# A change to a kernel

A Trainium2 kernel in raw Bass. Each change is traced through the code before it is run; then its result is given, and at the end why.

## The kernel

This version passes the check below. Parts that the changes do not touch are left out, as marked.

~~~python
import math
from contextlib import ExitStack
import concourse.bass as bass
from concourse import mybir
ALU = mybir.AluOpType
ACT = mybir.ActivationFunctionType
AXIS_FREE = mybir.AxisListType.X
F32 = mybir.dt.float32
F16 = mybir.dt.float16
BF16 = mybir.dt.bfloat16
I32 = mybir.dt.int32
I8 = mybir.dt.int8
REDUCE_MAX = bass.bass_isa.ReduceOp.max
P = 128
F = 256
FC = F // P
H = 4
DH = F // H
DV = DH + 1
PAIRS = H // 2
CHUNK = 256
KT = CHUNK // P
QG = 512
QT = QG // P
CLIP = 10.0
SCALE = float(DH) ** -0.5
RAW_CLIP = CLIP / SCALE
EXP_BIAS = CLIP - 6 * math.log(2.0)
SOURCE_BIAS = 12 * math.log(2.0)
# ... lines 30 to 36 stand in the diff
        return ctx.enter_context(nc.sbuf_tensor(f"{phase}_{name}", shape, dt))
    def ps(name, shape, dt):
        return ctx.enter_context(nc.psum_tensor(f"{phase}_{name}", shape, dt))
    def sem(name):
        return ctx.enter_context(nc.semaphore(f"{phase}_{name}"))
    return sb, ps, sem
def hold(engine, semaphore, value, held):
    engine.wait_ge(semaphore, value)
    engine.sem_inc(held, 1)
class Scratch:
    def __init__(self, nc, B, N):
        NT = N // P
        self.q = nc.dram_tensor("q_split", [B, PAIRS, 2, P, N], F16, kind="Internal")
        self.k = nc.dram_tensor("k_split", [B, PAIRS, 2, P, N], F16, kind="Internal")
        self.v = nc.dram_tensor("v_split", [B, H, P, NT * 2 * DV], F16, kind="Internal")
        self.edge_mask = nc.dram_tensor("edge_mask_16", [P, NT, N], BF16, kind="Internal")
        self.ctx = nc.dram_tensor("context", [B, N, F], F32, kind="Internal")
        self.x1 = nc.dram_tensor("x_layer1", [B, N, F], F32, kind="Internal")
        self.v1 = nc.dram_tensor("v1_ones", [B, H, P, NT * DV], F32, kind="Internal")
        self.e = nc.dram_tensor("edge_terms", [B, P, NT * 2 * H], F32, kind="Internal")
        self.src = nc.dram_tensor("src_rows", [B * H * NT, P], F32, kind="Internal")
        self.factors = nc.dram_tensor("factors", [B, H, P, FACTORS * NT], F32, kind="Internal")
class Constants:
    def __init__(self, nc, ctx):
        sb, ps, sem = allocators(nc, ctx, "const")
        self.ident = sb("ident", [P, P], F32)
        self.ident16 = sb("ident16", [P, P], BF16)
        self.woT = sb("woT", [P, FC, F], F32)
        self.w1 = sb("w1", [P, FC, F + 2 * H], F32)
        self.bo = sb("bo", [P, F], F32)
# ... lines 67 to 71 left out
        self.source_bias = sb("source_bias", [P, 1], F32)
    def for_layer0(self, nc, ctx, N):
        sb, ps, sem = allocators(nc, ctx, "layer0")
# ... lines 75 to 81 left out
    def for_layer1(self, nc, ctx, N):
        sb, ps, sem = allocators(nc, ctx, "layer1")
        self.edge_mask = sb("edge_mask", [P, N // P, N], BF16)
        self.no_edge = sb("no_edge", [P, N], BF16)
def prepare_weights(nc, c, w):
    with ExitStack() as ctx:
        sb, ps, sem = allocators(nc, ctx, "weights")
        raw = sb("raw_weights", [P, 4, FC, F], F32)
        a_rows = sb("a_rows", [P, 2, DH], F32)
        product = sb("product", [P, 2, FC * H, DH], F32)
# ... lines 92 to 100 left out
        sp_held = sem("sp_held")
        block = ctx.enter_context(nc.Block())
        @block.sync
        def _(sp):
            for m, name in enumerate(("Wq", "Wk", "Wv", "Wo")):
                sp.dma_start(raw[:, m], w[name].rearrange("(c p) f -> p c f", p=P)).then_inc(raw_loaded, DMA)
            sp.dma_start(c.w1[:, :, 0:F], w["W"].rearrange("(c p) f -> p c f", p=P)).then_inc(w1_loaded, DMA)
            sp.dma_start(a_rows[:].rearrange("p s d -> p (s d)"), w["a"].partition_broadcast(P)).then_inc(w1_loaded, DMA)
            for dst, name in ((c.bv, "bv"), (c.bo, "bo"), (c.gamma, "gamma"), (c.beta, "beta")):
                sp.dma_start(dst[:], w[name].partition_broadcast(P)).then_inc(rows_loaded, DMA)
            with nc.allow_non_contiguous_dma(reason="two small bias columns"):
                for dst, name in ((c.bq, "bq"), (c.bk, "bk")):
                    sp.dma_start(dst[:], w[name].rearrange("(c p) -> p c", p=P)).then_inc(rows_loaded, DMA)
            hold(sp, rows_loaded, 6 * DMA, sp_held)
        @block.gpsimd
        def _(pool):
# ... lines 117 to 128 left out
        def _(pe):
            pe.wait_ge(raw_loaded, 4 * DMA)
            pe.wait_ge(ident_ready, 1)
            for m in range(4):
                for oc in range(FC):
                    for fc in range(FC):
                        mm = nc.tensor.transpose(turned[m][:, fc, oc * P:(oc + 1) * P],
                                                 raw[:, m, oc, fc * P:(fc + 1) * P], c.ident[:])
                mm.then_inc(turned_ready, 1)
        @block.scalar
        def _(act):
            for m, dst in enumerate((c.wqT, c.wkT, c.wvT, c.woT)):
                act.wait_ge(turned_ready, m + 1)
                nc.scalar.copy(dst[:], turned[m][:]).then_inc(copied, 1)
            act.wait_ge(copied, 4)
        @block.vector
        def _(dve):
# ... lines 146 to 160 left out
def project_layer0(nc, c, s, x, adj, B, N):
    NT = N // P
    STEP = 512
# ... lines 164 to 171 left out
    STEPS = N // STEP
    assert STEPS % 2 == 0
    with ExitStack() as ctx:
        sb, ps, sem = allocators(nc, ctx, "project")
# ... lines 176 to 193 left out
        low_ready = sem("low_ready")
# ... lines 195 to 206 left out
        sp_held = sem("sp_held")
# ... lines 208 to 363 left out
def attend_layer0(nc, c, s, B, N):
    NQ, NCH = N // QG, N // CHUNK
    HEAD_UNITS = NQ * NCH
    BODY_UNITS = 2 * HEAD_UNITS
    PAIR_COUNT = B * PAIRS
    UNITS = BODY_UNITS * PAIR_COUNT
    GROUPS = 2 * NQ
    NT = N // P
# ... lines 372 to 376 left out
    with ExitStack() as ctx:
        sb, ps, sem = allocators(nc, ctx, "attend0")
# ... lines 379 to 381 left out
        values = [sb(f"values{i}", [P, NT, 2, DV], F16) for i in range(2)]
        probs = [sb(f"probs{i}", [P, KT, QG], F32) for i in range(P_RING)]
        rest = [sb(f"rest{i}", [P, KT, QG], F16) for i in range(P_RING)]
        sums = [sb(f"sums{i}", [P, NCH * QT, DV], F32) for i in range(2)]
        inverse = [sb(f"inverse{i}", [P, NCH * QT], F32) for i in range(2)]
        scaled = sb("scaled", [P, NCH * QT, DH], F32)
# ... lines 388 to 400 left out
        inverse_ready = sem("inverse_ready")
        group_free = sem("group_free")
        pool_step = sem("pool_step")
        context_ready = sem("context_ready")
        context_stored = [sem(f"context_stored{i}") for i in range(2)]
        sp_held = sem("sp_held")
        block = ctx.enter_context(nc.Block())
        LEVELS = NCH.bit_length() - 1
        assert NCH == 1 << LEVELS and LEVELS >= 1
        def unit(u):
            return u // HEAD_UNITS, u % HEAD_UNITS // NCH, u % NCH
        POOL_UNITS = [u % 2 == 1 for u in range(BODY_UNITS)]
# ... lines 413 to 568 left out
        def _(pool):
# ... lines 570 to 611 left out
            FIRST_STEP = NCH - LEVELS - 1
# ... lines 613 to 617 left out
def finish_layer0(nc, c, s, x, B, N):
    NT = N // P
    TILES = NT // 2
    CHUNKS = TILES // 2
    V1 = F + 2 * H
    with ExitStack() as ctx:
        sb, ps, sem = allocators(nc, ctx, "finish0")
# ... lines 625 to 631 left out
        stats = sb("stats", [P, TILES, 6], F32)
        moments = sb("moments", [P, 2, TILES, 2], F32)
        var_eps = sb("var_eps", [P, 2, TILES], F32)
        rstd = sb("rstd", [P, 2, TILES], F32)
# ... lines 636 to 646 left out
        dve_step = sem("dve_step")
        moments_ready = sem("moments_ready")
        pool_step = sem("pool_step")
        held = sem("held")
        rstd_ready = sem("rstd_ready")
# ... lines 652 to 657 left out
        stored = [sem(f"stored{i}") for i in range(2)]
        sp_held = sem("sp_held")
# ... lines 660 to 725 left out
        def _(pe):
            def front(b, i):
# ... lines 728 to 737 left out
                def project(k):
                    pe.wait_ge(turned_copied, CHUNKS * half + k + 1)
                    pe.wait_ge(added, CHUNKS * half + (k - 1 if k >= 2 else 0))
                    for t in range(2):
                        for fc in range(FC):
                            mm = nc.tensor.matmul(o_ps[k % 2][:, t, :], contextT[k % 2][:, fc, t, :],
# ... lines 744 to 750 left out
            def back(b, i):
                half = 2 * b + i
                pe.wait_ge(out_ready, half + 1)
                for k in range(CHUNKS):
                    if k >= 2:
                        pe.wait_ge(out_copied, CHUNKS * half + k - 1)
                    for fc in range(FC):
                        for t in range(2):
                            mm = nc.tensor.transpose(out_turn_ps[k % 2][:, fc, t, :],
                                                     x_out[i][:, 2 * k + t, fc * P:(fc + 1) * P], c.ident[:])
                    mm.then_inc(out_turned, 1)
                for t in range(TILES):
                    pe.wait_ge(out_copied, CHUNKS * half + t // 2 + 1)
                    pe.wait_ge(v1_ready, TILES * half + (t - 1 if t >= 2 else 0))
                    for fc in range(FC):
                        mm = nc.tensor.matmul(v1_ps[t % 2][:, 0:V1], outT[i][:, t // 2, fc, t % 2, :],
# ... lines 767 to 779 left out
        def _(act):
            def front(b, i):
                half = 2 * b + i
                for k in range(CHUNKS):
                    count = CHUNKS * half + k
                    act.wait_ge(turned, count + 1)
                    if not (isinstance(count, int) and count < 2):
                        act.wait_ge(projected, count - 1)
                    nc.scalar.copy(contextT[k % 2][:], turn_ps[k % 2][:]).then_inc(turned_copied, 1)
            def back(b, i):
# ... lines 790 to 793 left out
                if not (isinstance(b, int) and b == 0):
                    act.wait_ge(stored[i], STORES * DMA * b)
# ... lines 796 to 812 left out
        def _(dve):
            with dve.Fori(0, B) as b:
                for i in range(2):
                    half = 2 * b + i
                    X, G = x_in[i], x_out[i]
                    dve.wait_ge(biased, half + 1)
                    for k in range(CHUNKS):
                        dve.wait_ge(projected, CHUNKS * half + k + 1)
                        nc.vector.tensor_tensor(X[:, 2 * k:2 * k + 2, :], o_ps[k % 2][:], X[:, 2 * k:2 * k + 2, :],
                                                ALU.add).then_inc(added, 1)
                    dve.wait_ge(added, CHUNKS * (half + 1))
                    for norm in range(2):
                        source = (X, G)[norm]
                        for t in range(TILES):
                            last = nc.vector.bn_stats(stats[:, t, :], source[:, t, :])
                        last.then_inc(dve_step, 1)
# ... lines 829 to 831 left out
                        last.then_inc(moments_ready, 1)
                        dve.wait_ge(moments_ready, 2 * half + norm + 1)
                        if norm == 0:
# ... lines 835 to 838 left out
                            last.then_inc(dve_step, 1)
                            dve.wait_ge(dve_step, 4 * half + 2)
                            dve.wait_ge(rstd_ready, 2 * half + 1)
# ... lines 842 to 845 left out
                            last.then_inc(dve_step, 1)
                            dve.wait_ge(dve_step, 4 * half + 3)
                        else:
                            dve.wait_ge(rstd_ready, 2 * half + 2)
                            for t in range(TILES):
                                last = nc.vector.tensor_scalar(G[:, t, :], G[:, t, :], moments[:, 1, t, 0:1],
                                                               rstd[:, 1, t:t + 1], ALU.subtract, ALU.mult)
                            last.then_inc(out_ready, 1)
def prepare_layer1(nc, c, s, B, N):
    NT = N // P
    COLS = B * H * NT
    BLOCKS = COLS // P
    MM = 512
    with ExitStack() as ctx:
        sb, ps, sem = allocators(nc, ctx, "prepare1")
# ... lines 861 to 868 left out
        exponents = sb("exponents", [P, 2, B, H, NT], F32)
        factors = sb("factors", [P, B, H, FACTORS, NT], F32)
        rows = sb("src_rows_sb", [P, BLOCKS, P], F32)
        ones = sb("ones16", [P, P], BF16)
        rows_ps = ps("rows_ps", [P, BLOCKS, P], F32)
        degree = ps("degree", [P, N], F32)
        loaded = sem("edge_loaded")
        highest_ready = sem("highest_ready")
        top_ready = sem("top_ready")
        src_ready = sem("src_ready")
# ... lines 879 to 884 stand in the diff
        rows_copied = sem("rows_copied")
        no_edge_ready = sem("no_edge_ready")
        stored = sem("stored")
        sp_held = sem("sp_held")
        block = ctx.enter_context(nc.Block())
        @block.sync
        def _(sp):
            sp.dma_start(edge[:].rearrange("p b t e -> p b (t e)"), s.e[:, :, :].rearrange("b p w -> p b w")
                         ).then_inc(loaded, DMA)
# ... lines 894 to 900 stand in the diff
            hold(sp, stored, (B + 1) * DMA, sp_held)
        @block.gpsimd
        def _(pool):
# ... lines 904 to 909 left out
        def _(pe):
            pe.wait_ge(ones_ready, 1)
            for j in range(NT):
                for q in range(N // MM):
                    mm = nc.tensor.matmul(degree[:, q * MM:(q + 1) * MM], ones[:],
                                          c.edge_mask[:, j, q * MM:(q + 1) * MM], start=j == 0, stop=j == NT - 1)
            mm.then_inc(degree_ready, 1)
            pe.wait_ge(src_ready, 1)
            for k in range(BLOCKS):
                mm = nc.tensor.transpose(rows_ps[:, k, :],
                                         src[:].rearrange("p b h t -> p (b h t)")[:, k * P:(k + 1) * P], c.ident[:])
            mm.then_inc(rows_ready, 1)
        @block.scalar
        def _(act):
# ... lines 924 to 931 stand in the diff
        @block.vector
        def _(dve):
            dve.wait_ge(loaded, DMA)
            dst = edge[:, :, :, H:2 * H].rearrange("p b t h -> p b h t")
            for b in range(B):
                last = nc.vector.tensor_reduce(highest[:, b], dst[:, b], AXIS_FREE, ALU.max)
            last.then_inc(highest_ready, 1)
            for b in range(B):
# ... lines 940 to 946 stand in the diff
                at = top[:, b].unsqueeze(2).to_broadcast([P, H, NT])
                nc.vector.tensor_tensor(d[:, b], dst[:, b], at, ALU.subtract)
                last = nc.vector.tensor_tensor(total[:, b], src[:, b], at, ALU.add)
            last.then_inc(dve_step, 1)
            dve.wait_ge(dve_step, 1)
            nc.vector.tensor_scalar(small[:], total[:], SLOPE, None, ALU.mult).then_inc(dve_step, 1)
            dve.wait_ge(dve_step, 2)
            nc.vector.tensor_tensor(largest[:], total[:], small[:], ALU.max).then_inc(dve_step, 1)
# ... lines 955 to 960 stand in the diff
def attend_layer1(nc, c, s, out, B, N):
    NT = N // P
    TH = NT // 2
    W = N // 2
    GROUPS = 2 * H
# ... lines 966 to 1002 stand in the diff
        split_part = sem("split_part")
        total_part = sem("total_part")
# ... lines 1005 to 1020 stand in the diff
        held = sem("held")
        rstd_ready = sem("rstd_ready")
        shift_ready = sem("shift_ready")
        normed = sem("normed")
        stored = sem("out_stored")
        sp_held = sem("sp_held")
        block = ctx.enter_context(nc.Block())
        def wrapped(b, u):
# ... lines 1029 to 1038 stand in the diff
                i = h % 2
                head = H * b + h
                bb, hh = (b, h) if h < H else (b + 1, h - H)
                if not (isinstance(head, int) and head < 2):
                    hold(sp, steep_ready, 2 * NT * (head - 1), sp_held)
                    hold(sp, split_ready, head - 1, sp_held)
                    hold(sp, sums_scaled, 2 + 2 * (head - 1), sp_held)
                at = s.src[bass.ds(head * NT, NT), :].rearrange("t p -> (t p)").partition_broadcast(P)
                sp.dma_start(src_row[i][:], at).then_inc(loaded[i], DMA)
                at = s.factors[bass.ds(bb, 1), hh].rearrange("o p w -> (o p) w")
                sp.dma_start(factors[i][:].rearrange("p k t -> p (k t)"), at).then_inc(loaded[i], DMA)
                at = s.v1[bass.ds(bb, 1), hh].rearrange("o p w -> (o p) w")
                sp.dma_start(values[i][:].rearrange("p t d -> p (t d)"), at).then_inc(loaded[i], DMA)
            def half_of(t, b, k):
                return t[bass.ds(b, 1), k * TH * P:(k + 1) * TH * P, :].rearrange("o (t p) f -> p (o t) f", p=P)
            def load_x1(b, k):
                sp.dma_start(x1[:], half_of(s.x1, b, k)).then_inc(x1_loaded, DMA)
            def finish_batch(b, last):
                for k in range(2):
                    hold(sp, moments_ready, 2 * b + k + 1, sp_held)
                    if k == 0:
                        load_x1(b, 1)
# ... lines 1061 to 1067 stand in the diff
                load_head(0, h + 1)
            with sp.Fori(1, B - 1) as b:
                load_head(b, 1)
                finish_batch(b - 1, last=False)
                for h in range(1, H):
                    load_head(b, h + 1)
            load_head(B - 1, 1)
            finish_batch(B - 2, last=False)
# ... lines 1076 to 1087 stand in the diff
                v = values[i]
                def multiply(k):
                    if k == 0:
# ... lines 1091 to 1116 stand in the diff
                    nc.gpsimd.tensor_copy(total_high[i][:], total[:, 0]).then_inc(total_part, 1)
# ... lines 1118 to 1225 stand in the diff
                h, half, j = place(u)
                if half == 0 and j == 0:
                    act.wait_ge(loaded[h % 2], 3 * DMA * (H // 2 * b + h // 2 + 1))
# ... lines 1229 to 1259 stand in the diff
                edges = c.edge_mask[:, j, half * W:(half + 1) * W]
# ... lines 1261 to 1343 stand in the diff
    with ExitStack() as ctx:
        c = Constants(nc, ctx)
        with ExitStack() as layer0:
            c.for_layer0(nc, layer0, N)
# ... lines 1348 to 1354 left out
_WEIGHTS = {"Wq": "L0_gnn_Wq", "bq": "L0_gnn_bq", "Wk": "L0_gnn_Wk", "bk": "L0_gnn_bk", "Wv": "L0_gnn_Wv",
            "bv": "L0_gnn_bv", "Wo": "L0_gnn_Wo", "bo": "L0_gnn_bo", "gamma": "L0_gnn_gamma",
            "beta": "L0_gnn_beta", "W": "L1_gnn_W", "a": "L1_gnn_a"}
def kernel(**inputs):
# ... lines 1359 to 1363 left out
    for name in ("x", "adj", *_WEIGHTS.values()):
# ... lines 1365 to 1371 left out
~~~

## The check

Each version is built for the chip and then run in the instruction-level simulator with its race detector on. The run must end, and the outputs must be finite and agree with the reference within bounds. A version can fail by a data race, a semaphore race, a deadlock, NaN or inf, wrong values, a read of memory that it has not written, or a refusal by the build. The simulator fills memory that was never written with NaN and refuses most reads of bytes that still belong to an earlier tile.

## Change 1, to the kernel above

~~~diff
--- before.py
+++ after.py
@@ -30,7 +30,9 @@
 EPS = 1e-5
 SLOPE = 0.2
 STEEP = 2.0 ** 100
-FACTORS = 5
+FACTORS = 6
+STEEP_DST = 3
+TARGET = 4
 DMA = 16
 def allocators(nc, ctx, phase):
     def sb(name, shape, dt):
@@ -879,6 +881,7 @@
         dve_step = sem("dve_step")
         exponents_ready = sem("exponents_ready")
         exp_ready = sem("exp_ready")
+        negated = sem("negated")
         ones_ready = sem("ones_ready")
         degree_ready = sem("degree_ready")
         rows_ready = sem("rows_ready")
@@ -894,7 +897,7 @@
             hold(sp, rows_copied, 1, sp_held)
             width = min(P, COLS)
             sp.dma_start(s.src[:, :].rearrange("(k p) w -> p k w", p=width), rows[0:width]).then_inc(stored, DMA)
-            hold(sp, exp_ready, 4, sp_held)
+            hold(sp, negated, 1, sp_held)
             for b in range(B):
                 sp.dma_start(s.factors[b].rearrange("h p w -> p h w"),
                              factors[:, b].rearrange("p h k t -> p h (k t)")).then_inc(stored, DMA)
@@ -924,8 +927,9 @@
             act.wait_ge(rows_ready, 1)
             nc.scalar.copy(rows[:], rows_ps[:]).then_inc(rows_copied, 1)
             act.wait_ge(exponents_ready, 1)
-            for k, source, scale, bias in ((0, d[:], 1.0, c.source_bias[:]), (1, d[:], SLOPE, c.source_bias[:]),
-                                           (3, exponents[:, 0], 1.0, 0.0), (4, exponents[:, 1], 1.0, 0.0)):
+            for k, source, scale, bias in ((0, d[:], 1.0, c.source_bias[:]), (2, d[:], SLOPE, c.source_bias[:]),
+                                           (TARGET, exponents[:, 0], 1.0, 0.0),
+                                           (TARGET + 1, exponents[:, 1], 1.0, 0.0)):
                 nc.scalar.activation(factors[:, :, :, k, :].rearrange("p b h t -> p (b h) t"),
                                      source.rearrange("p b h t -> p (b h) t"), ACT.Exp, bias=bias, scale=scale
                                      ).then_inc(exp_ready, 1)
@@ -940,7 +944,7 @@
                 last = nc.vector.tensor_copy(src[:, b], edge[:, b, :, 0:H].rearrange("p t h -> p h t"))
             last.then_inc(src_ready, 1)
             for b in range(B):
-                last = nc.vector.tensor_scalar(factors[:, b, :, 2, :], dst[:, b], STEEP, None, ALU.mult)
+                last = nc.vector.tensor_scalar(factors[:, b, :, STEEP_DST, :], dst[:, b], STEEP, None, ALU.mult)
             dve.wait_ge(top_ready, 1)
             dve.wait_ge(src_ready, 1)
             for b in range(B):
@@ -955,6 +959,10 @@
             dve.wait_ge(dve_step, 3)
             nc.vector.tensor_tensor(exponents[:, 0], total[:], largest[:], ALU.subtract)
             nc.vector.tensor_tensor(exponents[:, 1], small[:], largest[:], ALU.subtract).then_inc(exponents_ready, 1)
+            dve.wait_ge(exp_ready, 4)
+            nc.vector.tensor_scalar(factors[:, :, :, 1, :].rearrange("p b h t -> p (b h) t"),
+                                    factors[:, :, :, 2, :].rearrange("p b h t -> p (b h) t"), -1.0, None, ALU.mult
+                                    ).then_inc(negated, 1)
             dve.wait_ge(degree_ready, 1)
             nc.vector.tensor_scalar(c.no_edge[:], degree[:], 0.0, None, ALU.is_equal).then_inc(no_edge_ready, 1)
             dve.wait_ge(no_edge_ready, 1)
@@ -966,37 +974,37 @@
     BODY_UNITS = GROUPS * NT
     R_RING, G_RING = 4, 8
     R_AHEAD = 2
-    NEG_LAG = 4
-    LATE = NEG_LAG + 4
-    BANK_T = 4
-    BANKS = max(TH // BANK_T, 1)
-    assert BODY_UNITS % G_RING == 0 and LATE <= NT and TH == BANKS * BANK_T and B > 2
+    BANK_T = 3
+    BANKS = -(-TH // BANK_T)
+    FORMED = [u % NT % 2 == 0 for u in range(BODY_UNITS)]
+    N_RING = sum(FORMED[:G_RING])
+    SCALE_AT, DIVIDE_AT = 2, 3
+    assert BODY_UNITS % G_RING == 0 and NT % 8 == 0 and B > 2
     with ExitStack() as ctx:
         sb, ps, sem = allocators(nc, ctx, "attend1")
         src_row = [sb(f"src_row{i}", [P, N], F32) for i in range(2)]
         factors = [sb(f"factors{i}", [P, FACTORS, NT], F32) for i in range(2)]
         values = [sb(f"values{i}", [P, NT, DV], F32) for i in range(2)]
         product = sb("product", [P, NT, DV], F32)
-        high = [sb(f"high{i}", [P, 2, NT, DV], BF16) for i in range(2)]
-        low_half = [sb(f"low_half{i}", [P, 2, NT, DV], F16) for i in range(2)]
+        high = [sb(f"high{i}", [P, NT, 3, DV], BF16) for i in range(2)]
+        low = [sb(f"low{i}", [P, NT, 3, DV], F16) for i in range(2)]
         total = sb("total", [P, NT // 2, DV], F32)
         total_high = [sb(f"total_high{i}", [P, DV], BF16) for i in range(2)]
         total_low = [sb(f"total_low{i}", [P, DV], F16) for i in range(2)]
         steep = [sb(f"steep{i}", [P, W], BF16) for i in range(R_RING)]
         positive = [sb(f"positive{i}", [P, W], BF16) for i in range(G_RING)]
-        negative = [sb(f"negative{i}", [P, W], BF16) for i in range(G_RING)]
-        scaled = [sb(f"scaled{i}", [P, 2, TH, DV], F32) for i in range(2)]
+        negative = [sb(f"negative{i}", [P, W], BF16) for i in range(N_RING)]
+        scaled = [sb(f"scaled{i}", [P, TH, 2, DV], F32) for i in range(2)]
         inverse = sb("inverse", [P, TH], F32)
         hidden = sb("hidden", [P, NT, F], F32)
         x1 = sb("x1", [P, TH, F], F32)
-        low = sb("low", [P, TH, F], F32)
+        work = sb("work", [P, TH, F], F32)
         stats = sb("stats", [P, TH, 6], F32)
         moments = sb("moments", [P, TH, 2], F32)
         var_eps = sb("var_eps", [P, TH], F32)
         rstd = sb("rstd", [P, TH], F32)
         shift = sb("shift", [P, TH], F32)
-        acc = [[[ps(f"acc{i}_{sign}_{k}", [P, BANK_T, P], F32) for k in range(BANKS)] for sign in range(2)]
-               for i in range(2)]
+        acc = [[ps(f"acc{i}_{k}", [P, BANK_T, 2, DV], F32) for k in range(BANKS)] for i in range(2)]
         loaded = [sem(f"head_loaded{i}") for i in range(2)]
         x1_loaded = sem("x1_loaded")
         pool_step = sem("pool_step")
@@ -1005,16 +1013,15 @@
         split_ready = sem("split_ready")
         steep_ready = sem("steep_ready")
         positive_ready = sem("positive_ready")
-        negative_dve = sem("negative_dve")
-        negative_pool = sem("negative_pool")
+        negative_ready = sem("negative_ready")
         matrices_free = sem("matrices_free")
         group_summed = sem("group_summed")
         sums_scaled = sem("sums_scaled")
         group_added = sem("group_added")
         inverse_ready = sem("inverse_ready")
         group_ready = sem("group_ready")
-        low_ready = sem("low_ready")
-        low_exp = sem("low_exp")
+        shifted = sem("shifted")
+        exp_ready = sem("exp_ready")
         dve_step = sem("dve_step")
         moments_ready = sem("moments_ready")
         variance_ready = sem("variance_ready")
@@ -1029,10 +1036,10 @@
             return (b + 1, u - BODY_UNITS) if u >= BODY_UNITS else (b, u)
         def place(u):
             return u // (2 * NT), u // NT % 2, u % NT
-        POOL_UNITS = [u % NT % 4 == 1 for u in range(BODY_UNITS)]
-        def negative_count(b, u):
-            mine = [x == POOL_UNITS[u] for x in POOL_UNITS]
-            return (negative_pool if POOL_UNITS[u] else negative_dve), sum(mine) * b + sum(mine[:u + 1])
+        def formed_before(u):
+            return sum(FORMED[:u])
+        def bank_tiles(k):
+            return slice(k * BANK_T, min((k + 1) * BANK_T, TH))
         @block.sync
         def _(sp):
             def load_head(b, h):
@@ -1061,7 +1068,8 @@
                     elif not last:
                         load_x1(b + 1, 0)
                     hold(sp, normed, 2 * b + k + 1, sp_held)
-                    sp.dma_start(half_of(out, b, k), low[:]).then_inc(stored, DMA)
+                    sp.dma_start(half_of(out, b, k), work[:]).then_inc(stored, DMA)
+            sp.sem_inc(stored, DMA)
             load_head(0, 0)
             load_x1(0, 0)
             for h in range(H):
@@ -1076,12 +1084,11 @@
             for h in range(1, H - 1):
                 load_head(B - 1, h + 1)
             finish_batch(B - 1, last=True)
-            hold(sp, stored, 2 * DMA * B, sp_held)
+            hold(sp, stored, DMA * (2 * B + 1), sp_held)
         @block.gpsimd
         def _(pool):
             LEVELS = (NT // 2).bit_length()
-            STEPS = 4 + LEVELS
-            STRIDE = NT // 8
+            STEPS = 6 + LEVELS
             def head_steps(b, h):
                 i = h % 2
                 head = H * b + h
@@ -1091,26 +1098,30 @@
                         pool.wait_ge(loaded[i], 3 * DMA * (H // 2 * b + h // 2 + 1))
                         if not (isinstance(head, int) and head < 2):
                             pool.wait_ge(sums_scaled, 2 + 2 * (head - 1))
-                    if k == 0 and not (isinstance(head, int) and head == 0):
+                    if k > 0:
+                        pool.wait_ge(pool_step, STEPS * head + 2 * k)
+                    elif not (isinstance(head, int) and head == 0):
                         pool.wait_ge(pool_step, STEPS * head)
-                    elif k == 1:
-                        pool.wait_ge(pool_step, STEPS * head + 2)
                     nc.gpsimd.tensor_tensor(product[:], v[:], factors[i][:, k, :].unsqueeze(2).to_broadcast(
                         [P, NT, DV]), ALU.mult).then_inc(split_part, 1)
-                    hold(pool, split_part, 2 * head + k + 1, held)
                 def take_high(k):
-                    nc.gpsimd.tensor_copy(high[i][:, k], product[:]).then_inc(pool_step, 1)
-                def rest(k):
+                    hold(pool, split_part, 3 * head + k + 1, held)
+                    nc.gpsimd.tensor_copy(high[i][:, :, k], product[:]).then_inc(pool_step, 1)
+                def take_low(k):
                     pool.wait_ge(pool_step, STEPS * head + 2 * k + 1)
-                    nc.gpsimd.tensor_tensor(low_half[i][:, k], product[:], high[i][:, k], ALU.subtract
+                    nc.gpsimd.tensor_tensor(low[i][:, :, k], product[:], high[i][:, :, k], ALU.subtract
                                             ).then_inc(pool_step, 1)
+                def split_one(k):
+                    multiply(k)
+                    take_high(k)
+                    take_low(k)
                 def add_all():
                     width = NT // 2
                     nc.gpsimd.tensor_tensor(total[:, 0:width], v[:, 0:width, :], v[:, width:2 * width, :],
                                             ALU.add).then_inc(pool_step, 1)
                     for level in range(1, LEVELS):
                         width //= 2
-                        pool.wait_ge(pool_step, STEPS * head + 4 + level)
+                        pool.wait_ge(pool_step, STEPS * head + 6 + level)
                         nc.gpsimd.tensor_tensor(total[:, 0:width], total[:, 0:width], total[:, width:2 * width],
                                                 ALU.add).then_inc(pool_step, 1)
                     hold(pool, pool_step, STEPS * (head + 1), held)
@@ -1118,108 +1129,111 @@
                     pool.wait_ge(total_part, head + 1)
                     nc.gpsimd.tensor_tensor(total_low[i][:], total[:, 0], total_high[i][:], ALU.subtract
                                             ).then_inc(split_ready, 1)
-                return [lambda: (multiply(0), take_high(0)), lambda: rest(0), lambda: (multiply(1), take_high(1)),
-                        lambda: rest(1), add_all]
-            def take_negative(b, u):
-                h, half, j = place(u)
-                pool.wait_ge(positive_ready, BODY_UNITS * b + u + 1)
-                pool.wait_ge(matrices_free, BODY_UNITS * b + u + 1)
-                nc.gpsimd.tensor_tensor(negative[u % G_RING][:], c.edge_mask[:, j, half * W:(half + 1) * W],
-                                        positive[u % G_RING][:], ALU.subtract).then_inc(negative_pool, 1)
-            def take_group(b, g):
+                return [lambda k=k: split_one(k) for k in range(3)] + [add_all]
+            def add_sums(b, g):
+                i = g % 2
+                pool.wait_ge(sums_scaled, 2 + GROUPS * b + g + 1)
+                nc.gpsimd.tensor_tensor(scaled[i][:, :, 0], scaled[i][:, :, 0], scaled[i][:, :, 1], ALU.add
+                                        ).then_inc(group_added, 1)
+            def divide_sums(b, g):
                 h, i = g // 2, g % 2
-                count = GROUPS * b + g
-                pool.wait_ge(sums_scaled, 2 + count + 1)
-                nc.gpsimd.tensor_tensor(scaled[i][:, 0], scaled[i][:, 0], scaled[i][:, 1], ALU.add
-                                        ).then_inc(group_added, 1)
-                if g == 0 and not (isinstance(b, int) and b == 0):
-                    pool.wait_ge(normed, 2 * b)
-                pool.wait_ge(inverse_ready, count + 1)
-                nc.gpsimd.tensor_tensor(hidden[:, i * TH:(i + 1) * TH, h * DH:(h + 1) * DH], scaled[i][:, 0, :, 0:DH],
+                if h == 0 and not (isinstance(b, int) and b == 0):
+                    pool.wait_ge(normed, 2 * b - 1 + i)
+                pool.wait_ge(inverse_ready, GROUPS * b + g + 1)
+                nc.gpsimd.tensor_tensor(hidden[:, i * TH:(i + 1) * TH, h * DH:(h + 1) * DH], scaled[i][:, :, 0, 0:DH],
                                         inverse[:].unsqueeze(2).to_broadcast([P, TH, DH]), ALU.mult
                                         ).then_inc(group_ready, 1)
-            def take_low(b, k):
-                if k == 0:
-                    hold(pool, group_ready, GROUPS * (b + 1), held)
-                if not (isinstance(b, int) and b == 0 and k == 0):
-                    hold(pool, stored, DMA * (2 * b + k), held)
-                nc.gpsimd.tensor_scalar(low[:], hidden[:, k * TH:(k + 1) * TH], 0.0, None, ALU.min
-                                        ).then_inc(low_ready, 1)
+            def shift_x1(b, k):
+                hold(pool, x1_loaded, DMA * (2 * b + k + 1), held)
+                nc.gpsimd.tensor_scalar(x1[:], x1[:], -1.0, None, ALU.add).then_inc(shifted, 1)
             def take_rstd(b, k):
                 pool.wait_ge(moments_ready, 2 * b + k + 1)
                 nc.gpsimd.tensor_tensor(var_eps[:], moments[:, :, 1], c.eps[:, 0:TH], ALU.add
                                         ).then_inc(variance_ready, 1)
                 pool.wait_ge(variance_ready, 2 * b + k + 1)
                 nc.gpsimd.tensor_tensor(rstd[:], var_eps[:], c.minus_half[:, 0:TH], ALU.pow).then_inc(rstd_ready, 1)
+            def group(b, g):
+                add_sums(b, g)
+                divide_sums(b, g)
             def batch(b, first=False, last=False):
-                for u in range(BODY_UNITS):
-                    h, half, j = place(u)
-                    if POOL_UNITS[u]:
-                        take_negative(b, u)
-                    if half == 1 and j % STRIDE == 0 and j // STRIDE < 5 and not (last and h == H - 1):
-                        (head_steps(b, h + 1) if h + 1 < H else head_steps(b + 1, 0))[j // STRIDE]()
-                    g = u // NT - 1
-                    if j == LATE - 1 and g >= 0:
-                        take_group(b, g)
-                    elif j == LATE - 1 and not first:
-                        take_group(b - 1, GROUPS - 1)
-                        tail(b - 1)
+                for h in range(H):
+                    if h > 0:
+                        group(b, 2 * h - 1)
+                    elif not first:
+                        group(b - 1, GROUPS - 1)
+                        take_rstd(b - 1, 0)
+                        shift_x1(b - 1, 1)
+                    if not (last and h == H - 1):
+                        steps = head_steps(b, h + 1) if h + 1 < H else head_steps(b + 1, 0)
+                        for step in steps[:2]:
+                            step()
+                    group(b, 2 * h)
+                    if not (last and h == H - 1):
+                        for step in steps[2:]:
+                            step()
+                    if h == 0 and not first:
+                        take_rstd(b - 1, 1)
+                        shift_x1(b, 0)
                 if last:
-                    take_group(b, GROUPS - 1)
-                    tail(b)
-            def tail(b):
-                for k in range(2):
-                    take_low(b, k)
-                    take_rstd(b, k)
+                    group(b, GROUPS - 1)
+                    take_rstd(b, 0)
+                    shift_x1(b, 1)
+                    take_rstd(b, 1)
             for step in head_steps(0, 0):
                 step()
+            shift_x1(0, 0)
             batch(0, first=True)
             with pool.Fori(1, B - 1) as b:
                 batch(b)
             batch(B - 1, last=True)
         @block.tensor
         def _(pe):
-            def matrix(b, u, sign):
+            def unit(b, u):
                 h, half, j = place(u)
-                if j == 0 and sign == 0:
+                if j == 0:
                     if half == 0:
                         pe.wait_ge(split_ready, H * b + h + 1)
                     pe.wait_ge(sums_scaled, GROUPS * b + 2 * h + half + 1)
-                if sign == 0:
+                if FORMED[u]:
+                    pe.wait_ge(negative_ready, formed_before(BODY_UNITS) * b + formed_before(u + 1))
+                else:
                     pe.wait_ge(positive_ready, BODY_UNITS * b + u + 1)
-                else:
-                    ready, count = negative_count(b, u)
-                    pe.wait_ge(ready, count)
-                w = (positive, negative)[sign][u % G_RING]
+                parts = (high[h % 2], low[h % 2])
                 for t in range(TH):
-                    to = acc[half][sign][t // BANK_T][:, t % BANK_T, 0:DV]
-                    for part in range(2):
-                        mm = nc.tensor.matmul(to, w[:, t * P:(t + 1) * P], (high, low_half)[part][h % 2][:, sign, j, :],
-                                              start=j == 0 and part == 0 and t % BANK_T == 0, stop=False,
-                                              skip_group_check=True)
-                if sign == 1:
-                    mm.then_inc(matrices_free, 1)
+                    to = acc[half][t // BANK_T][:, t % BANK_T].rearrange("p s d -> p (s d)")
+                    cols = slice(t * P, (t + 1) * P)
+                    edges = c.edge_mask[:, j, half * W + t * P:half * W + (t + 1) * P]
+                    first = j == 0 and t % BANK_T == 0
+                    if FORMED[u]:
+                        products = [(to[:, 0:DV], positive[u % G_RING][:, cols], 0, 1),
+                                    (to[:, DV:2 * DV], negative[formed_before(u) % N_RING][:, cols], 2, 3)]
+                    else:
+                        products = [(to[:, 0:2 * DV], positive[u % G_RING][:, cols], 0, 2),
+                                    (to[:, DV:2 * DV], edges, 2, 3)]
+                    for dst, matrix, start, stop in products:
+                        for part in parts:
+                            mm = nc.tensor.matmul(dst, matrix,
+                                                  part[:, j, start:stop, :].rearrange("p k d -> p (k d)"),
+                                                  start=first, stop=False, skip_group_check=True)
+                            first = False
+                mm.then_inc(matrices_free, 1)
                 if j == NT - 1:
                     for t in range(TH):
-                        to = acc[half][sign][t // BANK_T][:, t % BANK_T, 0:DV]
                         tile = (half * TH + t) * P
-                        for part in range(2):
-                            mm = nc.tensor.matmul(to, c.no_edge[:, tile:tile + P], (total_high, total_low)[part][h % 2][:],
-                                                  start=False, stop=part == 1 and t % BANK_T == BANK_T - 1,
-                                                  skip_group_check=True)
-                    if sign == 1:
-                        mm.then_inc(group_summed, 1)
+                        for sign in range(2):
+                            to = acc[half][t // BANK_T][:, t % BANK_T, sign]
+                            for part, total_part in enumerate((total_high, total_low)):
+                                mm = nc.tensor.matmul(to, c.no_edge[:, tile:tile + P], total_part[h % 2][:],
+                                                      start=False, skip_group_check=True,
+                                                      stop=part == 1 and sign == 1 and (t + 1) % BANK_T == 0)
+                    mm.then_inc(group_summed, 1)
             pe.sem_inc(matrices_free, G_RING)
-            for u in range(NEG_LAG):
-                matrix(0, u, 0)
-            with pe.Fori(0, B - 1) as b:
+            with pe.Fori(0, B) as b:
                 for u in range(BODY_UNITS):
-                    matrix(*wrapped(b, u + NEG_LAG), 0)
-                    matrix(b, u, 1)
-            for u in range(BODY_UNITS):
-                if u + NEG_LAG < BODY_UNITS:
-                    matrix(B - 1, u + NEG_LAG, 0)
-                matrix(B - 1, u, 1)
+                    unit(b, u)
+        EXP_AT = (SCALE_AT + 5, NT + SCALE_AT + 6)
+        RESIDUAL_AT = tuple(u + 3 for u in EXP_AT)
+        NORM_AT = tuple(u + 11 for u in EXP_AT)
         @block.scalar
         def _(act):
             def unit(b, u):
@@ -1229,31 +1243,34 @@
                 if not (isinstance(b, int) and b == 0 and u < R_RING):
                     act.wait_ge(positive_ready, BODY_UNITS * b + u - R_RING + 1)
                 nc.scalar.activation(steep[u % R_RING][:], src_row[h % 2][:, half * W:(half + 1) * W], ACT.Relu,
-                                     bias=factors[h % 2][:, 2, j:j + 1], scale=STEEP).then_inc(steep_ready, 1)
+                                     bias=factors[h % 2][:, STEEP_DST, j:j + 1], scale=STEEP
+                                     ).then_inc(steep_ready, 1)
             def exponential(b, k):
-                act.wait_ge(low_ready, 2 * b + k + 1)
-                nc.scalar.activation(low[:], low[:], ACT.Exp).then_inc(low_exp, 1)
+                act.wait_ge(group_ready, GROUPS * (b + 1) - 1 + k)
+                act.wait_ge(stored, DMA * (2 * b + k + 1))
+                nc.scalar.activation(work[:], hidden[:, k * TH:(k + 1) * TH], ACT.Exp).then_inc(exp_ready, 1)
             def norm(b, k):
                 act.wait_ge(shift_ready, 2 * b + k + 1)
                 for t in range(TH):
-                    last = nc.scalar.activation(low[:, t, :], hidden[:, k * TH + t, :], ACT.Identity,
+                    last = nc.scalar.activation(work[:, t, :], hidden[:, k * TH + t, :], ACT.Identity,
                                                 bias=shift[:, t:t + 1], scale=rstd[:, t:t + 1])
                 last.then_inc(normed, 1)
-            TAIL = {LATE + 4: lambda b: exponential(b, 0), LATE + 7: lambda b: (norm(b, 0), exponential(b, 1)),
-                    LATE + 10: lambda b: norm(b, 1)}
             def batch(b, first=False):
                 for u in range(BODY_UNITS):
                     unit(b, u)
-                    if u in TAIL and not first:
-                        TAIL[u](b - 1)
+                    if u in EXP_AT and not first:
+                        exponential(b - 1, EXP_AT.index(u))
+                    if u in NORM_AT and not first:
+                        norm(b - 1, NORM_AT.index(u))
             batch(0, first=True)
             with act.Fori(1, B) as b:
                 batch(b)
-            for part in TAIL.values():
-                part(B - 1)
+            for k in range(2):
+                exponential(B - 1, k)
+                norm(B - 1, k)
         @block.vector
         def _(dve):
-            def unit(b, u):
+            def take_positive(b, u):
                 h, half, j = place(u)
                 dve.wait_ge(steep_ready, BODY_UNITS * b + u + 1)
                 dve.wait_ge(matrices_free, BODY_UNITS * b + u + 1)
@@ -1261,83 +1278,90 @@
                 nc.vector.tensor_tensor(positive[u % G_RING][:], steep[u % R_RING][:], edges, ALU.min
                                         ).then_inc(positive_ready, 1)
             def take_negative(b, u):
-                if POOL_UNITS[u]:
+                if not FORMED[u]:
                     return
                 h, half, j = place(u)
                 edges = c.edge_mask[:, j, half * W:(half + 1) * W]
                 dve.wait_ge(positive_ready, BODY_UNITS * b + u + 1)
-                nc.vector.tensor_tensor(negative[u % G_RING][:], edges, positive[u % G_RING][:], ALU.subtract
-                                        ).then_inc(negative_dve, 1)
+                nc.vector.tensor_tensor(negative[formed_before(u) % N_RING][:], edges, positive[u % G_RING][:],
+                                        ALU.subtract).then_inc(negative_ready, 1)
             def scale_sums(b, g):
                 h, i = g // 2, g % 2
                 count = GROUPS * b + g
                 dve.wait_ge(group_summed, count + 1)
                 if not (isinstance(count, int) and count < 2):
                     dve.wait_ge(group_ready, count - 1)
-                for sign in range(2):
-                    factor = factors[h % 2][:, 3 + sign, i * TH:(i + 1) * TH].unsqueeze(2)
-                    for k in range(BANKS):
-                        tiles = slice(k * BANK_T, (k + 1) * BANK_T)
-                        last = nc.vector.tensor_tensor(
-                            scaled[i][:, sign, tiles, :], acc[i][sign][k][:, :, 0:DV],
-                            factor[:, tiles].to_broadcast([P, BANK_T, DV]), ALU.mult)
+                factor = factors[h % 2][:, TARGET:TARGET + 2, i * TH:(i + 1) * TH].rearrange("p s t -> p t s")
+                for k in range(BANKS):
+                    tiles = bank_tiles(k)
+                    count = tiles.stop - tiles.start
+                    last = nc.vector.tensor_tensor(
+                        scaled[i][:, tiles], acc[i][k][:, 0:count],
+                        factor[:, tiles].unsqueeze(3).to_broadcast([P, count, 2, DV]), ALU.mult)
                 last.then_inc(sums_scaled, 1)
             def invert(b, g):
                 count = GROUPS * b + g
                 dve.wait_ge(group_added, count + 1)
                 if not (isinstance(count, int) and count == 0):
                     dve.wait_ge(group_ready, count)
-                nc.vector.reciprocal(inverse[:], scaled[g % 2][:, 0, :, DH]).then_inc(inverse_ready, 1)
-            def residual(b, k):
+                nc.vector.reciprocal(inverse[:], scaled[g % 2][:, :, 0, DH]).then_inc(inverse_ready, 1)
+            def residual_steps(b, k):
                 step = 3 * (2 * b + k)
                 part = hidden[:, k * TH:(k + 1) * TH]
-                dve.wait_ge(low_exp, 2 * b + k + 1)
-                nc.vector.scalar_tensor_tensor(out=part, in0=part, scalar=0.0, in1=low[:], op0=ALU.max, op1=ALU.add
-                                               ).then_inc(dve_step, 1)
-                dve.wait_ge(dve_step, step + 1)
-                dve.wait_ge(x1_loaded, DMA * (2 * b + k + 1))
-                nc.vector.scalar_tensor_tensor(out=part, in0=part, scalar=-1.0, in1=x1[:], op0=ALU.add, op1=ALU.add
-                                               ).then_inc(dve_step, 1)
-                dve.wait_ge(dve_step, step + 2)
-                for t in range(TH):
-                    last = nc.vector.bn_stats(stats[:, t, :], hidden[:, k * TH + t, :])
-                last.then_inc(dve_step, 1)
-                hold(dve, dve_step, step + 3, held)
-                for t in range(TH):
-                    last = nc.vector.bn_aggr(moments[:, t, :], stats[:, t, :])
-                last.then_inc(moments_ready, 1)
-            def take_shift(b, k):
-                dve.wait_ge(rstd_ready, 2 * b + k + 1)
-                nc.vector.scalar_tensor_tensor(out=shift[:], in0=moments[:, :, 0], scalar=-1.0, in1=rstd[:],
-                                               op0=ALU.mult, op1=ALU.mult).then_inc(shift_ready, 1)
-            TAIL = {LATE + 2: lambda b: residual(b, 0), LATE + 3: lambda b: take_shift(b, 0),
-                    LATE + 5: lambda b: residual(b, 1), LATE + 6: lambda b: take_shift(b, 1)}
+                def add_x1():
+                    dve.wait_ge(exp_ready, 2 * b + k + 1)
+                    dve.wait_ge(shifted, 2 * b + k + 1)
+                    nc.vector.scalar_tensor_tensor(out=work[:], in0=work[:], scalar=1.0, in1=x1[:], op0=ALU.min,
+                                                   op1=ALU.add).then_inc(dve_step, 1)
+                def add_positive():
+                    dve.wait_ge(dve_step, step + 1)
+                    nc.vector.scalar_tensor_tensor(out=part, in0=part, scalar=0.0, in1=work[:], op0=ALU.max,
+                                                   op1=ALU.add).then_inc(dve_step, 1)
+                def take_stats():
+                    dve.wait_ge(dve_step, step + 2)
+                    for t in range(TH):
+                        last = nc.vector.bn_stats(stats[:, t, :], hidden[:, k * TH + t, :])
+                    last.then_inc(dve_step, 1)
+                def take_moments():
+                    hold(dve, dve_step, step + 3, held)
+                    for t in range(TH):
+                        last = nc.vector.bn_aggr(moments[:, t, :], stats[:, t, :])
+                    last.then_inc(moments_ready, 1)
+                def take_shift():
+                    dve.wait_ge(rstd_ready, 2 * b + k + 1)
+                    nc.vector.scalar_tensor_tensor(out=shift[:], in0=moments[:, :, 0], scalar=-1.0, in1=rstd[:],
+                                                   op0=ALU.mult, op1=ALU.mult).then_inc(shift_ready, 1)
+                return [add_x1, add_positive, take_stats, take_moments, take_shift]
+            RESIDUAL_STEP = {at + offset: (k, n) for k, at in enumerate(RESIDUAL_AT)
+                             for n, offset in enumerate((0, 2, 4, 5, 7))}
             def batch(b, first=False, last=False):
                 for u in range(BODY_UNITS):
                     if not (last and u + R_AHEAD >= BODY_UNITS):
-                        unit(*wrapped(b, u + R_AHEAD))
+                        take_positive(*wrapped(b, u + R_AHEAD))
                     take_negative(b, u)
                     j = u % NT
                     g = u // NT - 1
                     if g >= 0 or not first:
                         at = (b, g) if g >= 0 else (b - 1, GROUPS - 1)
-                        if j == LATE - 2:
+                        if j == SCALE_AT:
                             scale_sums(*at)
-                        if j == LATE - 1:
+                        if j == DIVIDE_AT:
                             invert(*at)
-                    if u in TAIL and not first:
-                        TAIL[u](b - 1)
+                    if u in RESIDUAL_STEP and not first:
+                        k, n = RESIDUAL_STEP[u]
+                        residual_steps(b - 1, k)[n]()
             dve.sem_inc(sums_scaled, 2)
             for u in range(R_AHEAD):
-                unit(0, u)
+                take_positive(0, u)
             batch(0, first=True)
             with dve.Fori(1, B - 1) as b:
                 batch(b)
             batch(B - 1, last=True)
             scale_sums(B - 1, GROUPS - 1)
             invert(B - 1, GROUPS - 1)
-            for part in TAIL.values():
-                part(B - 1)
+            for k in range(2):
+                for step in residual_steps(B - 1, k):
+                    step()
 def program(nc, x, adj, weights, out):
     B, N, _ = x.shape
     s = Scratch(nc, B, N)
~~~

### Trace

1. Inventory, in diff order.
- Constants: `FACTORS` 5 to 6; new `STEEP_DST = 3`, `TARGET = 4`. They widen `s.factors` and both `factors` tiles.
- prepare_layer1: new semaphore `negated`. Sync waits on it in place of `exp_ready` 4. The Exp rows become 0, 2, 4, 5, the steep row 3, and vector writes row 1.
- attend_layer1 buffers: `high`, `low` as [P, NT, 3, DV]; `negative` ring `N_RING`; `scaled` reordered; `low` renamed `work`; `acc` as [P, 3, 2, DV].
- Semaphores: `negative_ready`, `shifted`, `exp_ready` replace five names.
- Sync: `sp.sem_inc(stored, DMA)`, and a final count of `DMA * (2 * B + 1)`.
- Pool: three products per head, `shift_x1`, groups reordered, negatives removed.
- Tensor: one `unit` per matrix, with two forms of product.
- Scalar: `EXP_AT`, `NORM_AT`; exponential from `hidden` to `work`.
- Vector: `take_positive`, all negatives, `residual_steps` spread by `RESIDUAL_STEP`.

2. Are all six factor rows written before the store? Scalar writes 0, 2, 4, 5, each with `then_inc(exp_ready, 1)`. Vector writes row 3 early, then runs `dve.wait_ge(exp_ready, 4)` and reads row 2 into row 1 with `then_inc(negated, 1)`. Sync holds on `negated` 1, which follows the four scalar writes through that wait. Row 3 is an earlier operation on the same in-order vector queue, ahead of `exponents_ready`, which the scalar Exps waited for. Closed.

3. Is the new algebra right? Rows are p0 = exp(d)v, p1 = -exp(0.2d)v, p2 = exp(0.2d)v. A formed unit adds M+ times p0 to the first 65 columns and (E - M+) times p2 to the next 65. An unformed unit adds M+ times [p0, p1] over 130 columns, then E times p2 over columns 65 to 129. Both give the same two sums. The high and low parts of p1 are exact negatives of those of p2, so cancellation leaves only fp32 rounding. `scale_sums` uses rows 4 and 5, as written. Closed.

4. PSUM written bits: for j = 0 the unit is even, hence formed. `first` is true only for t = 0, 3, 6 and turns False after one matmul, so one clear per acc tensor; the other columns find clear bits and overwrite. The Trainium skill's PSUM page describes this idiom as sound for disjoint columns in one bank. `acc` holds 3·2·65·4 = 1560 bytes, less than a 2 KiB bank; whether the builder pads each tensor to a bank is not printed, so no finding is drawn. If TH is not a multiple of 3, the last tensor never gets `stop`; that page says `last_mm` has no observable effect.

5. Rings. `FORMED[:8]` has 4 true values, so `N_RING` = 4. The slot of unit u is reused at unit u + 8. `take_negative(u)` follows `take_positive(u)` on vector, which waited `matrices_free` U + 1, with 8 seeded: unit U - 8 is done. Formed units per body are a multiple of 4, so slots stay aligned across bodies. Closed.

6. Pool steps: `pool_step` gains 6 + LEVELS per head, equal to `STEPS`. The wait `STEPS * head + 2 * k` covers `take_low(k - 1)` before `product` is rewritten; `split_part` reaches 3·head + k + 1. `add_all` for head h + 1 lies in `steps[2:]`, after `group(b, 2 * h)`; that sum needs tensor to have passed `split_ready` for head h, so `total` is no longer read by `total_low`. Closed.

7. `stored` is 16 after `sp.sem_inc`. `exponential(b, k)` waits 16·(2b + k + 1), so 2b + k stores are complete: the correct count for reusing `work`. The DMA page advises that a DMA semaphore be 0 at first DMA use, which this seeding disregards; nothing printed shows a refusal, so it stays a risk, not a finding.

8. The `x1` chain: `shift_x1` holds `x1_loaded`, then increments `shifted`; `add_x1` waits for it. Sync reloads only after `moments_ready`, which follows `add_x1`. For k = 1, pool waits on a load issued after the first moments, and pool has already passed `group(b - 1, 7)`. No cycle is found on that side.

9. The tail is now spread over units, so its positions on scalar and vector need comparison. `EXP_AT[0] = SCALE_AT + 5 = 7`. `RESIDUAL_AT[0] = 10`, with offsets 0, 2, 4, 5, 7: `add_x1` at 10, `add_positive` 12, `take_stats` 14, `take_moments` 15, `take_shift` 17. `NORM_AT[0] = 18`. These do not depend on N.

10. First batch with a tail: b = 1. Scalar at u = 7 runs unit 7, then `exponential(0, 0)`, which waits `group_ready` 7 and `stored` 16. Vector needs nothing beyond steep unit 9 by its u = 7. Group 6 finished within batch 0, so `group_ready` reaches 7. Vector at u = 10 takes positive 12, then waits `exp_ready` 1; scalar supplies it. No stall so far.

11. Can scalar reach `norm` while vector reaches `take_shift`? Scalar's loop is `unit(b, u)` followed by `if u in NORM_AT and not first: norm(...)`. At u = 18 it has issued units 0 to 18, bringing `steep_ready` to BODY_UNITS + 19, then stops at `act.wait_ge(shift_ready, 2 * b + k + 1)`, with value 1. Unit 19 stands behind that wait.

12. Vector's body at u = 17 begins with `take_positive(*wrapped(b, u + R_AHEAD))`, with `R_AHEAD = 2`: unit 19. Its first line, `dve.wait_ge(steep_ready, BODY_UNITS * b + u + 1)`, asks for BODY_UNITS + 20. Only after that does the same trip reach `residual_steps(b - 1, k)[n]()` with n = 4, the `take_shift` whose `then_inc(shift_ready, 1)` scalar awaits.

13. Is there another producer? `steep_ready` is incremented only by scalar's `unit`, and `shift_ready` only by `take_shift`. No earlier `take_shift` has run, because batch 0 is `first=True`, which skips the tail. So scalar waits for shift 1 before unit 19, and vector waits for unit 19 before shift 1. The cycle is independent of timing.

14. Comparison with the replaced schedule: shift at LATE + 3 needed steep unit LATE + 5, and norm stood at LATE + 7, leaving slack. Now the shift stands at EXP + 10 and needs unit EXP + 12, while norm stands at EXP + 11: one unit too early. The second half repeats it (shift at NT + 18, norm at NT + 19).

15. Weighing: the algebra, rings and step counts close; bank padding and the seeded DMA semaphore remain unproved risks. The certain fault is the scalar and vector cycle over `shift_ready` and `steep_ready` in batch 1, met on every schedule before any output of that batch. The forecast is a deadlock.

Verdict before the run: it deadlocks (chance of passing: 3 in 100).

### Result

The version deadlocked.

~~~text
DeadlockException: Deadlock detected!
simulate(): machine quiescent with 49 timeline(s) still parked — deadlock:
  core 0 I-10721: parked on SemWait { wait: SyncWait { sync_type: semaphore, id: 196, ant_name: Some("attend1_negative_ready"), wait_mode: sem_ge_reg, wait_value: None, wait_reg: Some("PE_tmp_10718") }, receive_overhead_ns: 29 }
~~~

## Trying a fix

Steps 11 to 13 already found this cycle, and step 14 its repeat in the second half. The message shows only tensor parked on `attend1_negative_ready`: with vector held at `take_positive` of unit 19, unit 18's negative never comes. `NORM_AT` must stand at least `R_AHEAD` units after `take_shift`.

~~~diff
--- before.py
+++ after.py
@@ -1234,5 +1234,5 @@
         EXP_AT = (SCALE_AT + 5, NT + SCALE_AT + 6)
         RESIDUAL_AT = tuple(u + 3 for u in EXP_AT)
-        NORM_AT = tuple(u + 11 for u in EXP_AT)
+        NORM_AT = tuple(u + 12 for u in EXP_AT)
         @block.scalar
         def _(act):
~~~

`norm` moves to units 19 and NT + 20, so scalar has issued the very steep unit that vector takes before each `take_shift`. The waits of pool and sync follow in order. With NT 16 the first norm still precedes `exponential` k = 1 at unit 24; with NT 8 it would not, though the size is not printed. Batch 1 onward and the packing of `acc` into banks may hide a second fault, but a pass is more likely. Chance of passing: 82 in 100.

The patched version passed the check.

The pass confirms the cause and shows that no second fault that this check can see hid behind it; the patched version was not run on a chip. Moving `norm` one unit later cures the cycle in both halves with one line and adds no wait. It gives up no part of the change. The forecast's doubt about the packing of `acc` did not come true in this check.

## Why change 1 failed

A wait may stand on one engine only after everything that the awaited producer itself needs from that engine. The rule comes from the code: each engine runs its own instructions in order. Before the change the shift stood at `LATE + 3` and needed unit LATE + 5, while its norm stood at `LATE + 7`. A chip would hang too: the Trainium skill's PSUM page calls the ScalarE and VectorE queues strict FIFO, and no other instruction supplies either count.

The trace in hindsight. One step is false in a detail that the verdict does not rest on: step 1 says that three semaphores replace five names, but the diff removes four, `negative_dve`, `negative_pool`, `low_ready` and `low_exp`. Steps 11 to 13 decided it, and step 14's second-half numbers, NT + 18 and NT + 19, recount correctly. The trace did not follow the stall to the tensor engine, where the message appears.

Step 4's list t = 0, 3, 6 holds for TH of 7 to 9, which the printed lines do not fix by themselves. The pass rules out NT 8: there scalar would reach `exponential` k = 1 at unit 16 and wait for the store that follows the first `norm`, which stands behind it at unit 19. Step 14 calls norm one unit too early, and the patched version, which moves it by just that unit, passes. It keeps the accumulator layout, which settles the bank doubt for the simulator, and step 7's seeded semaphore; neither was run on a chip.

To carry over. When a tail is spread over the trips of loops on two engines and one loop runs ahead, write down for each cross-engine wait the unit already issued before it and the unit that the producing trip needs first. Here the wait must stand no earlier than the producer's trip plus `R_AHEAD`.
